# A change to a kernel

A Trainium2 kernel in Tile for eight cores. Each change is traced through the code before it is run; then its result is given, and at the end why.

## The inputs

From the reference program:

~~~python
kernel_name = 'mk_conv_seq_d2_conv_nchw512_0b164e'
~~~

The reference program's inputs, by name, type and shape, before any split over the cores:

~~~text
x: bfloat16 [8, 512, 32, 32]
L0_conv_gn_gamma: bfloat16 [512]
L0_conv_gn_beta: bfloat16 [512]
L0_conv_wq: bfloat16 [512, 512]
L0_conv_bq: bfloat16 [512]
L0_conv_wk: bfloat16 [512, 512]
L0_conv_bk: bfloat16 [512]
L0_conv_wv: bfloat16 [512, 512]
L0_conv_bv: bfloat16 [512]
L0_conv_wo: bfloat16 [512, 512]
L0_conv_bo: bfloat16 [512]
L0_conv_ln_gamma: bfloat16 [512]
L0_conv_ln_beta: bfloat16 [512]
L1_conv_gn_scale: bfloat16 [512]
L1_conv_gn_bias: bfloat16 [512]
L1_conv_qkv_w: bfloat16 [1536, 512]
L1_conv_qkv_b: bfloat16 [1536]
L1_conv_proj_w: bfloat16 [512, 512]
L1_conv_proj_b: bfloat16 [512]
~~~

## The kernel

This version passes the check below.

~~~python
import math
from collections import deque
import concourse.bass as bass
from concourse import mybir
from concourse.kernels.custom_comms.operand import get_peer_info
from concourse.libnrt import PhysicalAddress, logical_to_physical_core_id
from concourse.masks import make_identity
BF = mybir.dt.bfloat16
F32 = mybir.dt.float32
ALU = mybir.AluOpType
AF = mybir.ActivationFunctionType
ENG = mybir.EngineType
P = 128
C = 512
T = 1024
NT = C // P
RMIN, RMAX = math.exp(-64.0), math.exp(40.0)
GROUPS = [list(range(8))]
def _rsqrt(nc, small, dst, src):
    lnv = small.tile([P, dst.shape[1]], F32, name="lnv", bufs=4)
    nc.scalar.activation(out=lnv[:], in_=src, func=AF.Ln)
    nc.scalar.activation(out=dst, in_=lnv[:], func=AF.Exp, scale=-0.5)
def _mean_e2(nc, small, me, stats, ct, nchunk):
    mv = small.tile([P, 2], F32, name="mv", bufs=4)
    nc.vector.bn_aggr(out=mv[:], in_=stats[:, ct, 0:nchunk, :])
    nc.vector.tensor_copy(out=me[:, 0, ct:ct + 1], in_=mv[:, 0:1])
    nc.vector.scalar_tensor_tensor(out=me[:, 1, ct:ct + 1], in0=mv[:, 0:1], scalar=mv[:, 0:1], in1=mv[:, 1:2],
                                   op0=ALU.mult, op1=ALU.add)
def _gn_coef(nc, small, pg, gamma, beta):
    mu = small.tile([P, NT], F32, name="mu")
    nc.vector.tensor_copy(out=mu[:], in_=pg[:, 0, :])
    m2 = small.tile([P, NT], F32, name="m2")
    nc.vector.tensor_tensor(out=m2[:], in0=pg[:, 0, :], in1=mu[:], op=ALU.mult)
    ve = small.tile([P, NT], F32, name="ve")
    nc.vector.scalar_tensor_tensor(out=ve[:], in0=pg[:, 1, :], scalar=1e-5, in1=m2[:], op0=ALU.add, op1=ALU.subtract)
    rs = small.tile([P, NT], F32, name="rs")
    _rsqrt(nc, small, rs[:], ve[:])
    a = small.tile([P, NT], F32, name="ga")
    nc.vector.tensor_tensor(out=a[:], in0=rs[:], in1=gamma, op=ALU.mult)
    t = small.tile([P, NT], F32, name="gt")
    nc.vector.tensor_tensor(out=t[:], in0=mu[:], in1=a[:], op=ALU.mult)
    b = small.tile([P, NT], F32, name="gb")
    nc.vector.tensor_tensor(out=b[:], in0=beta, in1=t[:], op=ALU.subtract)
    return a, b
def input_shard_spec():
    return {}
def kernel(tc, ins, outs):
    nc = tc.nc
    out = outs[0]
    with tc.sbuf_pool(name="const", bufs=1) as const:
        with (
            tc.sbuf_pool(name="work", bufs=1) as work,
            tc.sbuf_pool(name="pp", bufs=9) as pp,
            tc.sbuf_pool(name="small", bufs=3) as small,
            tc.psum_pool(name="spool", bufs=3) as spool,
            tc.psum_pool(name="apool", bufs=1) as apool,
            tc.psum_pool(name="mpool", bufs=1) as mpool,
            tc.manual_schedule(engines={ENG.PE, ENG.Activation, ENG.Pool, ENG.DVE}),
        ):
            unsafe, shared = _emit(tc, nc, ins, out, const, work, pp, small, spool, apool, mpool)
        flag = nc.values_load(unsafe[0:1, 0:1], min_val=0, max_val=1)
        with tc.If(flag > 0):
            _careful(tc, nc, ins, out, *shared)
def _careful(tc, nc, ins, out, wT, cvec, cvec4, ident, gmat, e0, bo_row):
    xin = ins["x"].rearrange("b (ct p) h w -> b p ct (h w)", p=P)
    ov = out.rearrange("b (m p) h w -> b p m (h w)", p=P)
    with (
        tc.sbuf_pool(name="cwork", bufs=1) as work,
        tc.sbuf_pool(name="csmall", bufs=2) as small,
        tc.psum_pool(name="cs", bufs=2) as spool,
        tc.psum_pool(name="ct", bufs=1) as tpool,
        tc.psum_pool(name="ca", bufs=1) as apool,
        tc.psum_pool(name="cm", bufs=1) as mpool,
        tc.For_i(0, 8) as bi,
    ):
        xb = work.tile([P, NT, T], BF, name="cxb")
        nc.sync.dma_start(out=xb[:], in_=xin[bass.ds(bi, 1)].rearrange("b p ct t -> (b p) ct t"))
        x1 = work.tile([P, NT, T], BF, name="cx1")
        xn = work.tile([P, NT, T], BF, name="cxn")
        qt = work.tile([P, NT, T], BF, name="cqt")
        kt = work.tile([P, NT, T], BF, name="ckt")
        v = work.tile([P, 8, C], BF, name="cv")
        ctxT = work.tile([P, NT, T], BF, name="cctxT")
        o = work.tile([P, NT, T], BF, name="co")
        def layer(src, w, gamma, beta, biasq, biask, biasv, scale):
            stats = small.tile([P, NT, 2, 6], F32, name="cstats")
            me = small.tile([P, 2, NT], F32, name="cme")
            for ct in range(NT):
                for j in range(2):
                    nc.vector.bn_stats(out=stats[:, ct, j, :], in_=src[:, ct, j * 512:(j + 1) * 512])
                _mean_e2(nc, small, me, stats, ct, 2)
            pg = mpool.tile([P, 2, NT], F32, name="m")
            nc.tensor.matmul(pg[:], gmat[:].rearrange("p a b -> p (a b)"), me[:], start=True, stop=True)
            a, b = _gn_coef(nc, small, pg, gamma, beta)
            for ct in range(NT):
                nc.vector.tensor_scalar(out=xn[:, ct, :], in0=src[:, ct, :], scalar1=a[:, ct:ct + 1], scalar2=b[:, ct:ct + 1],
                                        op0=ALU.mult, op1=ALU.add)
            for dst, name, bias in ((qt, "q", biasq), (kt, "k", biask)):
                for p in range(NT):
                    ps = spool.tile([P, T], F32, name="cS")
                    for h in range(2):
                        for ct in range(NT):
                            nc.tensor.matmul(ps[:, h * 512:(h + 1) * 512], wT[name + w][:, ct, p * P:(p + 1) * P],
                                             xn[:, ct, h * 512:(h + 1) * 512], start=ct == 0, stop=ct == NT - 1)
                    nc.scalar.activation(out=dst[:, p, :], in_=ps[:], func=AF.Identity, bias=bias(p))
            for k in range(8):
                ps = mpool.tile([P, C], F32, name="m")
                for ct in range(NT):
                    nc.tensor.matmul(ps[:], xn[:, ct, k * P:(k + 1) * P], wT["v" + w][:, ct, :], start=ct == 0, stop=ct == NT - 1)
                nc.vector.tensor_copy(out=v[:, k, :], in_=ps[:])
            for t in range(8):
                pc = apool.tile([P, 8, 64], F32, name="cA")
                den = small.tile([P, 8, 1], F32, name="cden")
                for hd in range(8):
                    p, r = hd // 2, slice(hd % 2 * 64, hd % 2 * 64 + 64)
                    ps = spool.tile([P, T], F32, name="cS")
                    for h in range(2):
                        nc.tensor.matmul(ps[:, h * 512:(h + 1) * 512], qt[r, p, t * P:(t + 1) * P], kt[r, p, h * 512:(h + 1) * 512],
                                         start=True, stop=True, tile_position=(hd % 2 * 64, 0))
                    mx = small.tile([P, 1], F32, name="cmx")
                    nc.vector.tensor_reduce(out=mx[:], in_=ps[:], axis=mybir.AxisListType.X, op=ALU.max)
                    nm = small.tile([P, 1], F32, name="cnm")
                    nc.vector.tensor_scalar(out=nm[:], in0=mx[:], scalar1=-scale, scalar2=None, op0=ALU.mult)
                    pr = small.tile([P, T], BF, name="cP")
                    nc.scalar.activation(out=pr[:], in_=ps[:], func=AF.Exp, scale=scale, bias=nm[:], accum_out=den[:, hd, :])
                    pt = tpool.tile([P, 8, P], BF, name="cT")
                    for k in range(8):
                        nc.tensor.transpose(pt[:, k, :], pr[:, k * P:(k + 1) * P], ident[:])
                    prT = small.tile([P, 8, P], BF, name="cPT")
                    nc.vector.tensor_copy(out=prT[:], in_=pt[:])
                    for k in range(8):
                        nc.tensor.matmul(pc[:, hd, :], prT[:, k, :], v[:, k, hd * 64:(hd + 1) * 64],
                                         start=(k == 0 and hd == 0), stop=k == 7, skip_group_check=True)
                rd = small.tile([P, 8, 1], F32, name="crd")
                nc.vector.reciprocal(out=rd[:], in_=den[:])
                ctx = small.tile([P, 8, 64], BF, name="cctx")
                nc.vector.tensor_tensor(out=ctx[:], in0=pc[:], in1=rd[:].broadcast_to([P, 8, 64]), op=ALU.mult)
                pt = mpool.tile([P, NT, P], BF, name="m")
                for p in range(NT):
                    nc.tensor.transpose(pt[:, p, :], ctx[:, 2 * p:2 * p + 2, :].rearrange("p a b -> p (a b)"), ident[:])
                for p in range(NT):
                    nc.vector.tensor_scalar(out=ctxT[:, p, t * P:(t + 1) * P], in0=pt[:, p, :], scalar1=biasv(p), scalar2=None, op0=ALU.add)
        layer(xb, "0", cvec4("L0_conv_gn_gamma"), cvec4("L0_conv_gn_beta"), lambda p: cvec("L0_conv_bq", p),
              lambda p: cvec("L0_conv_bk", p), lambda p: cvec("L0_conv_bv", p), 64.0 ** -0.25)
        for ct in range(NT):
            nc.vector.tensor_scalar(out=xb[:, ct, :], in0=xb[:, ct, :], scalar1=cvec("L0_conv_ln_beta", ct), scalar2=None, op0=ALU.add)
        for t in range(8):
            ps = mpool.tile([P, C], F32, name="m")
            for ct in range(NT):
                nc.tensor.matmul(ps[:], ctxT[:, ct, t * P:(t + 1) * P], wT["o0"][:, ct, :], start=ct == 0, stop=False)
            nc.tensor.matmul(ps[:], e0[:], bo_row[:], start=False, stop=True)
            y = small.tile([P, C], BF, name="cy")
            st = small.tile([P, 6], F32, name="cst")
            nc.vector.bn_stats(out=st[:], in_=ps[:])
            mv = small.tile([P, 2], F32, name="cmv")
            nc.vector.bn_aggr(out=mv[:], in_=st[:])
            ve = small.tile([P, 1], F32, name="cve")
            nc.vector.tensor_scalar(out=ve[:], in0=mv[:, 1:2], scalar1=1e-5, scalar2=None, op0=ALU.add)
            rs = small.tile([P, 1], F32, name="crs")
            _rsqrt(nc, small, rs[:], ve[:])
            nc.vector.tensor_scalar(out=y[:], in0=ps[:], scalar1=mv[:, 0:1], scalar2=rs[:], op0=ALU.subtract, op1=ALU.mult)
            pt = mpool.tile([P, NT, P], BF, name="m")
            for ct in range(NT):
                nc.tensor.transpose(pt[:, ct, :], y[:, ct * P:(ct + 1) * P], ident[:])
            for ct in range(NT):
                nc.vector.scalar_tensor_tensor(out=x1[:, ct, t * P:(t + 1) * P], in0=pt[:, ct, :], scalar=cvec("L0_conv_ln_gamma", ct),
                                               in1=xb[:, ct, t * P:(t + 1) * P], op0=ALU.mult, op1=ALU.add)
        layer(x1, "1", cvec4("L1_conv_gn_scale"), cvec4("L1_conv_gn_bias"), lambda p: cvec("L1_conv_qkv_b", p),
              lambda p: cvec("L1_conv_qkv_b", 4 + p), lambda p: cvec("L1_conv_qkv_b", 8 + p), 0.125)
        for m in range(NT):
            for h in range(2):
                ps = mpool.tile([P, C], F32, name="m")
                for ct in range(NT):
                    nc.tensor.matmul(ps[:], wT["o1"][:, ct, m * P:(m + 1) * P], ctxT[:, ct, h * 512:(h + 1) * 512],
                                     start=ct == 0, stop=ct == NT - 1)
                nc.vector.scalar_tensor_tensor(out=o[:, m, h * 512:(h + 1) * 512], in0=ps[:], scalar=cvec("L1_conv_proj_b", m),
                                               in1=x1[:, m, h * 512:(h + 1) * 512], op0=ALU.add, op1=ALU.add)
        nc.sync.dma_start(out=ov[bass.ds(bi, 1)].rearrange("b p m t -> (b p) m t"), in_=o[:])
class Work:
    def __init__(self):
        self.items = []
        self.done = {}
        self.later = []
        self.g = 0
    def push(self, keys, fn, cost, deps=()):
        self.items.append((keys, fn, cost, [d if isinstance(d, tuple) and isinstance(d[1], int) and isinstance(d[0], tuple) else (d, 1) for d in deps]))
    def run(self, item, queued=True):
        if queued:
            self.items.remove(item)
        for key, _ in item[3]:
            self.need(key)
        item[1]()
        for key in item[0]:
            self.done[key] = self.g
    def need(self, key):
        while key not in self.done:
            item = next((i for i in self.items if key in i[0]), None)
            assert item is not None, key
            self.run(item)
    def fill(self, most):
        for item in self.items:
            if item[2] <= most and all(k in self.done and self.done[k] + d <= self.g for k, d in item[3]):
                self.run(item)
                return item[2]
        return 0.0
    def flush(self):
        due = [fn for g, fn in self.later if g <= self.g]
        self.later = [(g, fn) for g, fn in self.later if g > self.g]
        for fn in due:
            fn()
    def drain_before(self, t0):
        for item in list(self.items):
            if item in self.items and item[0][0][-1] != t0:
                self.run(item)
JOBS = [(p, t0, 256) for t0 in (0, 256, 512) for p in range(4)]
JOBS += [(p, t0, 128) for t0 in (768, 896) for p in range(4)]
LAST = 896
RANGES = [(0, 256), (256, 512), (512, 768), (768, 896), (896, 1024)]
def _job_start(t):
    return t // 2 * 256 if t < 6 else t * P
def _emit(tc, nc, ins, out, const, work, pp, small, spool, apool, mpool):
    xb = work.tile([P, NT, T], BF, name="xb")
    pid = nc.sync.partition_id()
    xin = ins["x"].rearrange("b (ct p) h w -> b ct p (h w)", p=P)
    for ct in range(NT):
        nc.sync.dma_start(out=xb[:, ct, :], in_=xin[bass.ds(pid, 1), ct].rearrange("b p t -> (b p) t"))
    wsrc = [
        ("q0", ins["L0_conv_wq"], 0), ("k0", ins["L0_conv_wk"], 0), ("v0", ins["L0_conv_wv"], 0), ("o0", ins["L0_conv_wo"], 0),
        ("q1", ins["L1_conv_qkv_w"], 0), ("k1", ins["L1_conv_qkv_w"], C), ("v1", ins["L1_conv_qkv_w"], 2 * C),
        ("o1", ins["L1_conv_proj_w"], 0),
    ]
    wT = {}
    for name, src, r0 in wsrc:
        wT[name] = const.tile([P, NT, C], BF, name="wT_" + name)
        for ct in range(NT):
            nc.sync.dma_start_transpose(out=wT[name][:, ct, :], in_=src[r0:r0 + C, ct * P:(ct + 1) * P])
    rows = [
        ("L0_conv_gn_gamma", 4), ("L0_conv_gn_beta", 4), ("L0_conv_bq", 4), ("L0_conv_bk", 4),
        ("L0_conv_bv", 4), ("L0_conv_ln_gamma", 4), ("L0_conv_ln_beta", 4),
        ("L1_conv_gn_scale", 4), ("L1_conv_gn_bias", 4), ("L1_conv_qkv_b", 12), ("L1_conv_proj_b", 4),
    ]
    nrow = sum(n for _, n in rows)
    vrows = [const.tile([16, P], BF, name="vrow0"), const.tile([nrow - 16, P], BF, name="vrow1")]
    col = {}
    r0 = 0
    nc.scalar.preload_act_table_set("natural_log_exp_and_others")
    ident = const.tile([P, P], BF, name="ident")
    make_identity(nc, ident[:])
    gmat = const.tile([P, 8, 16], F32, name="gmat")
    nc.gpsimd.memset(gmat[:], 1.0 / 16.0)
    nc.gpsimd.affine_select(out=gmat[:], in_=gmat[:], compare_op=ALU.is_ge, fill=0.0, base=0,
                            pattern=[[-16, 8], [0, 16]], channel_multiplier=1)
    nc.gpsimd.affine_select(out=gmat[:], in_=gmat[:], compare_op=ALU.is_ge, fill=0.0, base=15,
                            pattern=[[16, 8], [0, 16]], channel_multiplier=-1)
    for i, (name, n) in enumerate(rows):
        eng, part, off = (nc.scalar, vrows[0], 0) if i < 4 else (nc.gpsimd, vrows[1], 16)
        eng.dma_start(out=part[r0 - off:r0 - off + n, :], in_=ins[name].rearrange("(n p) -> n p", p=P))
        col[name] = r0
        r0 += n
    bo_row = const.tile([P, C], BF, name="bo_row")
    nc.vector.memset(bo_row[:], 0.0)
    nc.gpsimd.dma_start(out=bo_row[0:1, :], in_=ins["L0_conv_bo"].rearrange("(a n) -> a n", a=1))
    e0 = const.tile([P, P], BF, name="e0")
    nc.vector.memset(e0[:], 0.0)
    nc.vector.memset(e0[0:1, :], 1.0)
    gsum = const.tile([P, 8, 16], F32, name="gsum")
    nc.vector.tensor_scalar(out=gsum[:], in0=gmat[:], scalar1=1.0 / T, scalar2=None, op0=ALU.mult)
    cols = const.tile([P, nrow], F32, name="cols")
    def cvec(name, i):
        return cols[:, col[name] + i:col[name] + i + 1]
    def cvec4(name, off=0):
        return cols[:, col[name] + off:col[name] + off + 4]
    def ps_big():
        return spool.tile([P, 2, 512], F32, name="S")
    def ps_misc(shape, dt=F32):
        return mpool.tile(shape, dt, name="m")
    def warm(n):
        ps = ps_big()
        for i in range(n):
            nc.tensor.matmul(ps[:, i % 2, :], ident[:], bo_zero[:], start=True, stop=True)
    def load_cols(part):
        c0, n = (0, 16) if part == 0 else (16, nrow - 16)
        psv = ps_misc([P, n], BF)
        nc.tensor.transpose(psv[:], vrows[part][:], ident[0:n, 0:n])
        nc.vector.tensor_copy(out=cols[:, c0:c0 + n], in_=psv[:])
    def apply_gn(src, dst, a, b):
        for h in range(2):
            s, d = slice(h * 512, h * 512 + 512), dst[h]
            for ct in range(NT):
                if ct == 3:
                    nc.scalar.activation(out=d[:, ct, :], in_=src[:, ct, s], func=AF.Identity, scale=a[:, ct:ct + 1], bias=b[:, ct:ct + 1])
                else:
                    nc.vector.tensor_scalar(out=d[:, ct, :], in0=src[:, ct, s], scalar1=a[:, ct:ct + 1], scalar2=b[:, ct:ct + 1],
                                            op0=ALU.mult, op1=ALU.add)
    qk_tiles = {(n, p, h): work.tile([P, 512], BF, name=f"{n}t{p}{h}") for n in "qk" for p in range(NT) for h in range(2)}
    vx = [work.tile([P, 2, 8, 65], BF, name=f"vx{i}") for i in range(4)]
    for i in range(4):
        nc.vector.memset(vx[i][:, :, :, 64:65], 1.0)
    ctxT = {(p, t0): work.tile([P, nt], BF, name=f"ctxT{p}_{t0}") for p, t0, nt in JOBS}
    def ctx_cols(p, t):
        t0 = _job_start(t)
        return ctxT[p, t0][:, t * P - t0:(t + 1) * P - t0]
    rall = work.tile([P, 2, 64], F32, name="rall")
    mhalf = const.tile([P, 1], F32, name="mhalf")
    nc.vector.memset(mhalf[:], -0.5)
    bo_zero = const.tile([P, C], BF, name="bo_zero")
    nc.vector.memset(bo_zero[:], 0.0)
    def run_layer(xn, w, biasq, biask, biasv, scale, on_range, tail, after_qk):
        wk = Work()
        def qk(n, p, h, ps):
            for ct in range(NT):
                nc.tensor.matmul(ps, wT[n + w][:, ct, p * P:(p + 1) * P], xn[h][:, ct, :], start=ct == 0, stop=ct == NT - 1)
        def put(n, p, h, ps, on_act):
            o, bias = qk_tiles[n, p, h][:], biasq if n == "q" else biask
            if on_act:
                nc.scalar.activation(out=o, in_=ps, func=AF.Identity, bias=bias(p))
            else:
                nc.vector.tensor_scalar(out=o, in0=ps, scalar1=bias(p), scalar2=None, op0=ALU.add)
        def qk_item(n, p, h):
            def fn():
                ps = ps_misc([P, 512])
                qk(n, p, h, ps[:])
                put(n, p, h, ps[:], False)
            return fn
        def lead_qk(n, p, h, ps, on_act):
            qk(n, p, h, ps)
            put(n, p, h, ps, on_act)
            wk.done[(n, p, h)] = -9
        def lead_v(k2):
            ps = ps_big()
            for e in range(2):
                k = 2 * k2 + e
                for ct in range(NT):
                    nc.tensor.matmul(ps[:, e, :], xn[k // 4][:, ct, k % 4 * P:(k % 4 + 1) * P], wT["v" + w][:, ct, :], start=ct == 0, stop=ct == NT - 1)
            nc.vector.tensor_copy(out=vx[k2][:, :, :, 0:64], in_=ps[:].rearrange("p e (h d) -> p e h d", d=64))
        def ctx_item(parts):
            def fn():
                nt = parts[0][3]
                ps = (spool.tile([P, 4, 512], BF, name="S")[:, 0:len(parts), 0:nt] if parts[0][2] >= 768
                      else ps_misc([P, len(parts), nt], BF)[:])
                for n, (ctx, p, t0, _) in enumerate(parts):
                    for j in range(nt // P):
                        nc.tensor.transpose(ps[:, n, j * P:(j + 1) * P], ctx[:, 2 * j:2 * j + 2, :].rearrange("p a b -> p (a b)"), ident[:])
                for n, (_, p, t0, _) in enumerate(parts):
                    nc.vector.tensor_scalar(out=ctxT[p, t0][:], in0=ps[:, n, :], scalar1=biasv(p), scalar2=None, op0=ALU.add)
            return fn
        def push_qk(n, p, h):
            wk.push([(n, p, h)], qk_item(n, p, h), 1.0)
        for key in (("q", 1, 0), ("k", 1, 0), ("k", 1, 1), ("k", 2, 0), ("q", 2, 0), ("k", 2, 1), ("q", 3, 0), ("k", 3, 0), ("k", 3, 1)):
            push_qk(*key)
        for p in range(4):
            push_qk("q", p, 1)
        units = [(p, t0, nt, u) for p, t0, nt in JOBS for u in range(nt // 64)]
        n_units = len(units)
        ptile = {}
        acc = {}
        pend = []
        def emit_s(i):
            p, t0, nt, u = units[i]
            ne = 512 // nt
            wk.need(("q", p, t0 // 512))
            wk.need(("k", p, u * ne // 4))
            s = ps_big()
            for e in range(ne):
                for h in range(2):
                    k = ne * u + e
                    nc.tensor.matmul(s[:, h, e * nt:(e + 1) * nt], qk_tiles["k", p, k // 4][h * 64:(h + 1) * 64, k % 4 * P:(k % 4 + 1) * P],
                                     qk_tiles["q", p, t0 // 512][h * 64:(h + 1) * 64, t0 % 512:t0 % 512 + nt], start=True, stop=True,
                                     tile_position=(h * 64, 0), skip_group_check=True)
            pt = pp.tile([P, 2, 512], BF, name="pt")
            nc.scalar.activation(out=pt[:], in_=s[:], func=AF.Exp, scale=scale)
            ptile[i] = pt
        def emit_av(i):
            p, t0, nt, u = units[i]
            ne, nj = 512 // nt, nt // 64
            pt = ptile.pop(i)
            if u == 0:
                acc[0] = apool.tile([P, 4, 65], F32, name="acc")
            a = acc[0]
            for e in range(ne):
                k = ne * u + e
                for j in range(nj):
                    qc, h = j // 2, j % 2
                    c0 = e * nt + qc * P
                    nc.tensor.matmul(a[:, j, :], pt[:, h, c0:c0 + P], vx[k // 2][:, k % 2, 2 * p + h, :],
                                     start=(k == 0 and j == 0), stop=(k == 7), skip_group_check=True)
            if u == nj - 1:
                c0 = sum(m // 64 for _, _, m in JOBS[:JOBS.index((p, t0, nt))])
                r = rall[:, int(w), c0:c0 + nj].rearrange("p (a b) -> p a b", b=1)
                nc.vector.reciprocal(out=r, in_=a[:, 0:nj, 64:65])
                ctx = small.tile([P, 4, 64], BF, name="ctx", bufs=8)
                nc.vector.tensor_tensor(out=ctx[:, 0:nj, :], in0=a[:, 0:nj, 0:64], in1=r.broadcast_to([P, nj, 64]), op=ALU.mult)
                pend.append((ctx, p, t0, nt))
                if sum(x[3] for x in pend) == 512 or (t0 == LAST and p >= 2):
                    wk.done[("x", p, t0)] = wk.g
                    wk.push([("c", x[1], x[2]) for x in pend], ctx_item(pend[:]), 0.1 if t0 >= 768 else 0.25, [("x", p, t0)])
                    pend.clear()
                if p == 3:
                    if t0 < LAST:
                        on_range(wk, t0, t0 + nt)
        lead_qk("q", 0, 0, ps_misc([P, 512])[:], False)
        lead_qk("k", 0, 0, apool.tile([P, 512], F32, name="acc")[:], True)
        lead_qk("k", 0, 1, ps_misc([P, 512])[:], False)
        after_qk()
        emit_s(0)
        lead_v(0)
        for k2 in range(1, 4):
            emit_s(k2)
            wk.fill(1.0)
            lead_v(k2)
        emit_s(4)
        wk.fill(1.0)
        emit_s(5)
        ns, na = 6, 0
        while ns < n_units:
            wk.g += 1
            emit_s(ns)
            emit_s(ns + 1)
            ns += 2
            wk.flush()
            wk.fill(0.1)
            cheap = wk.fill(0.3)
            if ns < 12:
                wk.fill(1.0)
            lag = 6 if ns < 20 else 4 if ns < 36 else 2
            while ns - na > lag:
                emit_av(na)
                na += 1
            if cheap < 0.3:
                wk.fill(1.0)
        wk.g += 1
        wk.need(("c", 0, LAST))
        while na < n_units:
            emit_av(na)
            na += 1
        finish = tail(wk)
        wk.need(("c", 3, LAST))
        finish()
    stats0 = work.tile([P, NT, 2, 6], F32, name="stats0")
    me0 = work.tile([P, 2, NT], F32, name="me0")
    junk = work.tile([P, T], BF, name="junk")
    junk2 = work.tile([P, 256], BF, name="junk2")
    for ct in (2,):
        nc.scalar.activation(out=junk[:], in_=xb[:, ct, :], func=AF.Identity, scale=1.0 / T, accum_out=me0[:, 0, ct:ct + 1])
        nc.scalar.activation(out=junk[:], in_=xb[:, ct, :], func=AF.Square, scale=1.0 / 32.0, accum_out=me0[:, 1, ct:ct + 1])
    for ct in (0, 1, 3):
        for j in range(2):
            nc.vector.bn_stats(out=stats0[:, ct, j, :], in_=xb[:, ct, j * 512:(j + 1) * 512])
        _mean_e2(nc, small, me0, stats0, ct, 2)
    warm(10)
    load_cols(0)
    warm(6)
    xn = [work.tile([P, NT, 512], BF, name=f"xn{h}") for h in range(2)]
    gm = gmat[:].rearrange("p a b -> p (a b)")
    gs = gsum[:].rearrange("p a b -> p (a b)")
    pg = ps_misc([P, 2, NT])
    nc.tensor.matmul(pg[:], gm, me0[:], start=True, stop=True)
    warm(6)
    apply_gn(xb, xn, *_gn_coef(nc, small, pg, cvec4("L0_conv_gn_gamma"), cvec4("L0_conv_gn_beta")))
    xres = xb
    def after_qk0():
        load_cols(1)
        for ct in range(NT):
            nc.gpsimd.tensor_scalar(out=xres[:, ct, :], in0=xb[:, ct, :], scalar1=cvec("L0_conv_ln_beta", ct), scalar2=None, op0=ALU.add)
        n = every[tlast].shape[2]
        nc.gpsimd.memset(every[tlast][:, :, n - 2:n], 1.0)
    x1 = work.tile([P, NT, T], BF, name="x1")
    me1 = [work.tile([P, 2, NT], F32, name=f"me1_{i}") for i in range(len(RANGES))]
    ys = {}
    def proj0_item(wk, t):
        def fn():
            ps = ps_misc([P, 512])
            for ct in range(NT):
                nc.tensor.matmul(ps[:], ctx_cols(ct, t), wT["o0"][:, ct, :], start=ct == 0, stop=False)
            nc.tensor.matmul(ps[:], e0[:], bo_row[:], start=False, stop=True)
            z = small.tile([P, 512], BF, name="lz", bufs=3)
            nc.scalar.copy(out=z[:], in_=ps[:])
            st = small.tile([P, 6], F32, name="lst")
            nc.vector.bn_stats(out=st[:], in_=z[:])
            mv = small.tile([P, 2], F32, name="lmv")
            nc.vector.bn_aggr(out=mv[:], in_=st[:])
            rs = small.tile([P, 1], F32, name="lrs")
            ve = small.tile([P, 1], F32, name="lve")
            nc.vector.tensor_scalar(out=ve[:], in0=mv[:, 1:2], scalar1=1e-5, scalar2=None, op0=ALU.add)
            nc.gpsimd.tensor_tensor(out=rs[:], in0=ve[:], in1=mhalf[:], op=ALU.pow)
            y = small.tile([P, 512], BF, name="ly", bufs=6)
            ys[t] = y
            wk.later.append((wk.g + 2, lambda: nc.vector.tensor_scalar(out=y[:], in0=z[:], scalar1=mv[:, 0:1], scalar2=rs[:],
                                                                       op0=ALU.subtract, op1=ALU.mult)))
        return fn
    def ln0(t0, t1, end=False):
        n = (t1 - t0) // P
        i = RANGES.index((t0, t1))
        ps = ps_misc([P, NT, t1 - t0], BF)
        for ct in range(NT):
            for j in range(n):
                nc.tensor.transpose(ps[:, ct, j * P:(j + 1) * P], ys[t0 // P + j][:, ct * P:(ct + 1) * P], ident[:])
        def scale(c):
            nc.vector.scalar_tensor_tensor(out=x1[:, c, t0:t1], in0=ps[:, c, :], scalar=cvec("L0_conv_ln_gamma", c),
                                           in1=xres[:, c, t0:t1], op0=ALU.mult, op1=ALU.add, accum_out=me1[i][:, 0, c:c + 1])
        def square(c):
            if t0 >= 512:
                nc.scalar.activation(out=junk[:, 0:t1 - t0], in_=x1[:, c, t0:t1], func=AF.Square, accum_out=me1[i][:, 1, c:c + 1])
            else:
                nc.vector.scalar_tensor_tensor(out=junk2[:, 0:t1 - t0], in0=x1[:, c, t0:t1], scalar=1.0, in1=x1[:, c, t0:t1],
                                               op0=ALU.mult, op1=ALU.mult, accum_out=me1[i][:, 1, c:c + 1])
        def total():
            if i == 1:
                nc.vector.tensor_tensor(out=me1[0][:], in0=me1[0][:], in1=me1[1][:], op=ALU.add)
        if end:
            return [f for c in range(NT) for f in (lambda c=c: scale(c), lambda c=c: square(c))]
        return [lambda c=c: scale(c) for c in range(NT)] + [lambda c=c: square(c) for c in range(NT)] + [total]
    def ln0_item(wk, t0, t1):
        def fn():
            steps = ln0(t0, t1)
            for step in steps[:NT]:
                step()
            wk.later.extend((wk.g + (9 if t0 == 512 else 1), step) for step in steps[NT:])
        return fn
    def on_range0(wk, t0, t1):
        for t in range(t0 // P, t1 // P):
            wk.push([("p", t)], proj0_item(wk, t), 1.0, [("c", p, _job_start(t)) for p in range(4)])
        for a in range(t0, t1, 256):
            b = min(a + 256, t1)
            wk.push([("l", a)], ln0_item(wk, a, b), 0.3, [(("p", t), 3) for t in range(a // P, b // P)])
    def tail0(wk):
        wk.flush()
        wk.items = [i for i in wk.items if i[0] != [("l", 768)]]
        for _, square in wk.later:
            square()
        steps = ln0(768, LAST)
        for c in range(2):
            steps[c]()
            steps[NT + c]()
        pb = ps_big()
        ps = pb[:, 0, :]
        t = LAST // P
        nc.tensor.matmul(ps, e0[:], bo_row[:], start=True, stop=False)
        for ct in range(3):
            nc.tensor.matmul(ps, ctx_cols(ct, t), wT["o0"][:, ct, :], start=False, stop=False)
        def finish():
            nc.tensor.matmul(ps, ctx_cols(3, t), wT["o0"][:, 3, :], start=False, stop=True)
            warm(6)
            for c in range(2, NT):
                steps[c]()
                steps[NT + c]()
            st = small.tile([P, 6], F32, name="lst")
            nc.vector.bn_stats(out=st[:], in_=ps)
            mv = small.tile([P, 2], F32, name="lmv")
            nc.vector.bn_aggr(out=mv[:], in_=st[:])
            ve = small.tile([P, 1], F32, name="lve")
            nc.vector.tensor_scalar(out=ve[:], in0=mv[:, 1:2], scalar1=1e-5, scalar2=None, op0=ALU.add)
            rs = small.tile([P, 1], F32, name="lrs")
            _rsqrt(nc, small, rs[:], ve[:])
            for i in (2, 3):
                nc.vector.tensor_tensor(out=me1[0][:], in0=me1[0][:], in1=me1[i][:], op=ALU.add)
            y = small.tile([P, 512], BF, name="ly", bufs=6)
            nc.vector.tensor_scalar(out=y[:], in0=ps, scalar1=mv[:, 0:1], scalar2=rs[:], op0=ALU.subtract, op1=ALU.mult)
            ys[t] = y
            for step in ln0(LAST, T, end=True):
                step()
            warm(2)
        return finish
    ranges = RANGES[:3] + [(768, 1024)]
    tlast = ranges[-1][0]
    def width(t0, t1):
        return NT * (t1 - t0) + (2 if t0 == tlast else 0)
    def tokens(t, t0, t1):
        return t[:, 0:NT * (t1 - t0)].rearrange("p (m t) -> p m t", m=NT)
    every = {t0: work.tile([P, 7, width(t0, t1)], BF, name=f"every{t0}") for t0, t1 in ranges}
    ones = const.tile([P, 1], F32, name="ones")
    nc.vector.memset(ones[:], 1.0)
    unsafe = const.tile([1, 1], mybir.dt.int32, name="unsafe")
    run_layer(xn, "0", lambda p: cvec("L0_conv_bq", p), lambda p: cvec("L0_conv_bk", p), lambda p: cvec("L0_conv_bv", p),
              64.0 ** -0.25, on_range0, tail0, after_qk0)
    xn1 = xn
    pg = ps_misc([P, 2, NT])
    nc.tensor.matmul(pg[:], gs, me1[0][:], start=True, stop=False)
    nc.tensor.matmul(pg[:], gs, me1[-1][:], start=False, stop=True)
    warm(8)
    apply_gn(x1, xn1, *_gn_coef(nc, small, pg, cvec4("L1_conv_gn_scale"), cvec4("L1_conv_gn_bias")))
    ov = out.rearrange("b (m p) h w -> b p m (h w)", p=P)
    def own_flag(o):
        hi = small.tile([P, 1], F32, name="rhi")
        lo = small.tile([P, 1], F32, name="rlo")
        nc.vector.tensor_reduce(out=hi[:], in_=rall[:].rearrange("p a b -> p (a b)"), axis=mybir.AxisListType.X, op=ALU.max)
        nc.vector.tensor_reduce(out=lo[:], in_=rall[:].rearrange("p a b -> p (a b)"), axis=mybir.AxisListType.X, op=ALU.min)
        ok = small.tile([P, 1], F32, name="rok")
        nc.vector.tensor_scalar(out=ok[:], in0=hi[:], scalar1=RMAX, scalar2=None, op0=ALU.is_le)
        n = o.shape[1]
        nc.vector.scalar_tensor_tensor(out=o[:, n - 2:n], in0=lo[:].broadcast_to([P, 2]), scalar=RMIN, in1=ok[:].broadcast_to([P, 2]),
                                       op0=ALU.is_ge, op1=ALU.mult)
    def all_flags(o):
        n = o.shape[1]
        ok7 = small.tile([P, 1], F32, name="ok7")
        nc.vector.tensor_reduce(out=ok7[:], in_=every[tlast][:, :, n - 1], axis=mybir.AxisListType.X, op=ALU.min)
        ok8 = small.tile([P, 1], F32, name="ok8")
        nc.vector.tensor_tensor(out=ok8[:], in0=ok7[:], in1=o[:, n - 1:n], op=ALU.mult)
        ps = ps_misc([1, 1])
        nc.tensor.matmul(ps[:], ok8[:], ones[:], start=True, stop=True)
        nc.vector.tensor_scalar(out=unsafe[:], in0=ps[:], scalar1=127.5, scalar2=None, op0=ALU.is_lt)
    def chip_peer(arm, rank):
        node = arm.node_id_4
        return PhysicalAddress.from_phys(logical_to_physical_core_id(arm.logical - arm.logical % 8 + rank, node), node_id=node)
    with tc.collective(replica_groups=GROUPS, shared_outs=[every[t0][:] for t0, _ in ranges], sems=len(ranges)) as cc:
        def gather(o, t0, t1):
            i = ranges.index((t0, t1))
            for arm in tc.SwitchCoreId([ENG.Pool, ENG.SP], n=256):
                rank = arm.logical % 8
                if rank == 0:
                    if i == 0:
                        cc.wait_entry_barrier(synchronizes=[every[a][:] for a, _ in ranges])
                    inc = sum(get_peer_info(chip_peer(arm, r), arm.pa).peer_dma_mask.bit_count() for r in range(1, 8))
                    cc.wait_inc(cc.sems[i], inc, acquire=[every[t0][:]])
                    nc.sync.dma_start(out=ov[0, :, :, t0:t1], in_=tokens(o, t0, t1))
                    for b in range(1, 8):
                        nc.sync.dma_start(out=ov[b, :, :, t0:t1], in_=tokens(every[t0][:, b - 1, :], t0, t1))
                else:
                    to = get_peer_info(arm.pa, chip_peer(arm, 0))
                    cc.remote_dma(every[t0][:, rank - 1, :], o[:], remote_sem=cc.sems[i], pid=to.peer_pid,
                                  routing_id=to.peer_routing_id, dma_engine_mask=to.peer_dma_mask)
        pieces = {t0: work.tile([P, width(t0, t1)], BF, name=f"o{t0}") for t0, t1 in ranges}
        def piece(t0):
            r0, r1 = next(r for r in ranges if r[0] <= t0 < r[1])
            return pieces[r0], r0, r1, tokens(pieces[r0], r0, r1)
        def proj1_item(ms, t0, t1):
            def fn():
                n = t1 - t0
                o, r0, r1, view = piece(t0)
                ps = ps_misc([P, len(ms), n])
                for i, m in enumerate(ms):
                    for ct in range(NT):
                        nc.tensor.matmul(ps[:, i, :], wT["o1"][:, ct, m * P:(m + 1) * P], ctxT[ct, t0][:], start=ct == 0, stop=ct == NT - 1)
                for i, m in enumerate(ms):
                    nc.vector.scalar_tensor_tensor(out=view[:, m, t0 - r0:t1 - r0], in0=ps[:, i, :], scalar=cvec("L1_conv_proj_b", m),
                                                   in1=x1[:, m, t0:t1], op0=ALU.add, op1=ALU.add)
                if ms[-1] == 3 and t1 == r1:
                    gather(o, r0, r1)
            return fn
        def on_range1(wk, t0, t1):
            step = 512 // (t1 - t0)
            deps = [("c", p, s) for p in range(4) for _, s, _ in JOBS if t0 <= s < t1]
            for m in range(0, NT, step):
                wk.push([("p", m, t0)], proj1_item(list(range(m, m + step)), t0, t1), 1.0, deps)
        def tail1(wk):
            wk.drain_before(LAST)
            t0, t1 = RANGES[-1]
            n = t1 - t0
            o, r0, r1, view = piece(t0)
            pb = ps_big()
            ps = pb[:].rearrange("p a (b c) -> p (a b) c", c=n)
            per = 512 // n
            for ct in range(3):
                for m in range(NT):
                    nc.tensor.matmul(ps[:, m, :], wT["o1"][:, ct, m * P:(m + 1) * P], ctxT[ct, t0][:],
                                     start=(ct == 0 and m % per == 0), stop=False, skip_group_check=True)
            def finish():
                for m in range(NT):
                    nc.tensor.matmul(ps[:, m, :], wT["o1"][:, 3, m * P:(m + 1) * P], ctxT[3, t0][:], start=False, stop=True,
                                     skip_group_check=True)
                for m in range(NT):
                    nc.vector.scalar_tensor_tensor(out=view[:, m, t0 - r0:t1 - r0], in0=ps[:, m, :], scalar=cvec("L1_conv_proj_b", m),
                                                   in1=x1[:, m, t0:t1], op0=ALU.add, op1=ALU.add)
                own_flag(o)
                gather(o, r0, r1)
                all_flags(o)
            return finish
        run_layer(xn1, "1", lambda p: cvec("L1_conv_qkv_b", p), lambda p: cvec("L1_conv_qkv_b", 4 + p),
                  lambda p: cvec("L1_conv_qkv_b", 8 + p), 0.125, on_range1, tail1, lambda: None)
    return unsafe, (wT, cvec, cvec4, ident, gmat, e0, bo_row)
~~~

## The check

Each version is built for the chip and then run in the instruction-level simulator with its race detector on. The run must end, and the outputs must be finite and agree with the reference within bounds. A version can fail by a data race, a semaphore race, a deadlock, NaN or inf, wrong values, a read of memory that it has not written, or a refusal by the build. The simulator fills memory that was never written with NaN and refuses most reads of bytes that still belong to an earlier tile. Tile gives a tile its slot at its first write; tiles of one tag take their slots in the order in which the code first writes them, while other ready work may be reordered; a deadlock over slots is found when the kernel is built.

## Change 1, to the kernel above

~~~diff
--- before.py
+++ after.py
@@ -257,6 +257,9 @@
         eng.dma_start(out=part[r0 - off:r0 - off + n, :], in_=ins[name].rearrange("(n p) -> n p", p=P))
         col[name] = r0
         r0 += n
+    pb_row = const.tile([P, C], BF, name="pb_row")
+    nc.vector.memset(pb_row[:], 0.0)
+    nc.gpsimd.dma_start(out=pb_row[0:1, :], in_=ins["L1_conv_proj_b"].rearrange("(a n) -> a n", a=1))
     bo_row = const.tile([P, C], BF, name="bo_row")
     nc.vector.memset(bo_row[:], 0.0)
     nc.gpsimd.dma_start(out=bo_row[0:1, :], in_=ins["L0_conv_bo"].rearrange("(a n) -> a n", a=1))
@@ -426,7 +429,7 @@
             while ns - na > lag:
                 emit_av(na)
                 na += 1
-            if cheap < 0.3:
+            if cheap < 0.3 and (w == "0" or ns < n_units - 4):
                 wk.fill(1.0)
         wk.g += 1
         wk.need(("c", 0, LAST))
@@ -462,8 +465,7 @@
         load_cols(1)
         for ct in range(NT):
             nc.gpsimd.tensor_scalar(out=xres[:, ct, :], in0=xb[:, ct, :], scalar1=cvec("L0_conv_ln_beta", ct), scalar2=None, op0=ALU.add)
-        n = every[tlast].shape[2]
-        nc.gpsimd.memset(every[tlast][:, :, n - 2:n], 1.0)
+        nc.gpsimd.memset(every[tlast][:, :, :, 256:258], 1.0)
     x1 = work.tile([P, NT, T], BF, name="x1")
     me1 = [work.tile([P, 2, NT], F32, name=f"me1_{i}") for i in range(len(RANGES))]
     ys = {}
@@ -563,11 +565,9 @@
         return finish
     ranges = RANGES[:3] + [(768, 1024)]
     tlast = ranges[-1][0]
-    def width(t0, t1):
-        return NT * (t1 - t0) + (2 if t0 == tlast else 0)
-    def tokens(t, t0, t1):
-        return t[:, 0:NT * (t1 - t0)].rearrange("p (m t) -> p m t", m=NT)
-    every = {t0: work.tile([P, 7, width(t0, t1)], BF, name=f"every{t0}") for t0, t1 in ranges}
+    def row(t0, t1):
+        return t1 - t0 + (2 if t0 == tlast else 0)
+    every = {t0: work.tile([P, 7, NT, row(t0, t1)], BF, name=f"every{t0}") for t0, t1 in ranges}
     ones = const.tile([P, 1], F32, name="ones")
     nc.vector.memset(ones[:], 1.0)
     unsafe = const.tile([1, 1], mybir.dt.int32, name="unsafe")
@@ -580,62 +580,71 @@
     warm(8)
     apply_gn(x1, xn1, *_gn_coef(nc, small, pg, cvec4("L1_conv_gn_scale"), cvec4("L1_conv_gn_bias")))
     ov = out.rearrange("b (m p) h w -> b p m (h w)", p=P)
-    def own_flag(o):
+    ok_most = const.tile([P, 1], F32, name="ok_most")
+    def most_flags():
+        r = rall[:].rearrange("p a b -> p (a b)")[:, 0:126]
         hi = small.tile([P, 1], F32, name="rhi")
         lo = small.tile([P, 1], F32, name="rlo")
-        nc.vector.tensor_reduce(out=hi[:], in_=rall[:].rearrange("p a b -> p (a b)"), axis=mybir.AxisListType.X, op=ALU.max)
-        nc.vector.tensor_reduce(out=lo[:], in_=rall[:].rearrange("p a b -> p (a b)"), axis=mybir.AxisListType.X, op=ALU.min)
+        nc.vector.tensor_reduce(out=hi[:], in_=r, axis=mybir.AxisListType.X, op=ALU.max)
+        nc.vector.tensor_reduce(out=lo[:], in_=r, axis=mybir.AxisListType.X, op=ALU.min)
         ok = small.tile([P, 1], F32, name="rok")
         nc.vector.tensor_scalar(out=ok[:], in0=hi[:], scalar1=RMAX, scalar2=None, op0=ALU.is_le)
-        n = o.shape[1]
-        nc.vector.scalar_tensor_tensor(out=o[:, n - 2:n], in0=lo[:].broadcast_to([P, 2]), scalar=RMIN, in1=ok[:].broadcast_to([P, 2]),
-                                       op0=ALU.is_ge, op1=ALU.mult)
+        nc.vector.scalar_tensor_tensor(out=ok_most[:], in0=lo[:], scalar=RMIN, in1=ok[:], op0=ALU.is_ge, op1=ALU.mult)
+    def own_flag(o):
+        r = rall[:, 1, 62:64]
+        ok = small.tile([P, 2], F32, name="rok2")
+        nc.vector.tensor_scalar(out=ok[:], in0=r, scalar1=RMAX, scalar2=ok_most[:], op0=ALU.is_le, op1=ALU.mult)
+        nc.vector.scalar_tensor_tensor(out=o[:, NT - 1, 256:258], in0=r, scalar=RMIN, in1=ok[:], op0=ALU.is_ge, op1=ALU.mult)
     def all_flags(o):
-        n = o.shape[1]
         ok7 = small.tile([P, 1], F32, name="ok7")
-        nc.vector.tensor_reduce(out=ok7[:], in_=every[tlast][:, :, n - 1], axis=mybir.AxisListType.X, op=ALU.min)
+        nc.vector.tensor_reduce(out=ok7[:], in_=every[tlast][:, :, NT - 1, 256:258], axis=mybir.AxisListType.XY, op=ALU.min)
         ok8 = small.tile([P, 1], F32, name="ok8")
-        nc.vector.tensor_tensor(out=ok8[:], in0=ok7[:], in1=o[:, n - 1:n], op=ALU.mult)
+        nc.vector.tensor_tensor(out=ok8[:], in0=o[:, NT - 1, 256:257], in1=o[:, NT - 1, 257:258], op=ALU.mult)
+        nc.vector.tensor_tensor(out=ok8[:], in0=ok7[:], in1=ok8[:], op=ALU.mult)
         ps = ps_misc([1, 1])
         nc.tensor.matmul(ps[:], ok8[:], ones[:], start=True, stop=True)
         nc.vector.tensor_scalar(out=unsafe[:], in0=ps[:], scalar1=127.5, scalar2=None, op0=ALU.is_lt)
     def chip_peer(arm, rank):
         node = arm.node_id_4
         return PhysicalAddress.from_phys(logical_to_physical_core_id(arm.logical - arm.logical % 8 + rank, node), node_id=node)
-    with tc.collective(replica_groups=GROUPS, shared_outs=[every[t0][:] for t0, _ in ranges], sems=len(ranges)) as cc:
-        def gather(o, t0, t1):
-            i = ranges.index((t0, t1))
+    near = range(1, 4)
+    far = range(4, 8)
+    with tc.collective(replica_groups=GROUPS, shared_outs=[every[t0][:] for t0, _ in ranges], sems=len(ranges) + 1) as cc:
+        def gather(o, t0, t1, waits):
+            dst = every[t0]
             for arm in tc.SwitchCoreId([ENG.Pool, ENG.SP], n=256):
                 rank = arm.logical % 8
                 if rank == 0:
-                    if i == 0:
+                    if t0 == 0:
                         cc.wait_entry_barrier(synchronizes=[every[a][:] for a, _ in ranges])
-                    inc = sum(get_peer_info(chip_peer(arm, r), arm.pa).peer_dma_mask.bit_count() for r in range(1, 8))
-                    cc.wait_inc(cc.sems[i], inc, acquire=[every[t0][:]])
-                    nc.sync.dma_start(out=ov[0, :, :, t0:t1], in_=tokens(o, t0, t1))
+                    nc.sync.dma_start(out=ov[0, :, :, t0:t1], in_=o[:, :, 0:t1 - t0])
+                    for sem, ranks in waits:
+                        inc = sum(get_peer_info(chip_peer(arm, r), arm.pa).peer_dma_mask.bit_count() for r in ranks)
+                        cc.wait_inc(cc.sems[sem], inc, acquire=[dst[:, ranks[0] - 1:ranks[-1]]])
                     for b in range(1, 8):
-                        nc.sync.dma_start(out=ov[b, :, :, t0:t1], in_=tokens(every[t0][:, b - 1, :], t0, t1))
+                        nc.sync.dma_start(out=ov[b, :, :, t0:t1], in_=dst[:, b - 1, :, 0:t1 - t0])
                 else:
                     to = get_peer_info(arm.pa, chip_peer(arm, 0))
-                    cc.remote_dma(every[t0][:, rank - 1, :], o[:], remote_sem=cc.sems[i], pid=to.peer_pid,
+                    sem = next(s for s, ranks in waits if rank in ranks)
+                    cc.remote_dma(dst[:, rank - 1], o[:], remote_sem=cc.sems[sem], pid=to.peer_pid,
                                   routing_id=to.peer_routing_id, dma_engine_mask=to.peer_dma_mask)
-        pieces = {t0: work.tile([P, width(t0, t1)], BF, name=f"o{t0}") for t0, t1 in ranges}
+        pieces = {t0: work.tile([P, NT, row(t0, t1)], BF, name=f"o{t0}") for t0, t1 in ranges}
         def piece(t0):
             r0, r1 = next(r for r in ranges if r[0] <= t0 < r[1])
-            return pieces[r0], r0, r1, tokens(pieces[r0], r0, r1)
+            return pieces[r0], r0, r1
         def proj1_item(ms, t0, t1):
             def fn():
                 n = t1 - t0
-                o, r0, r1, view = piece(t0)
+                o, r0, r1 = piece(t0)
                 ps = ps_misc([P, len(ms), n])
                 for i, m in enumerate(ms):
                     for ct in range(NT):
                         nc.tensor.matmul(ps[:, i, :], wT["o1"][:, ct, m * P:(m + 1) * P], ctxT[ct, t0][:], start=ct == 0, stop=ct == NT - 1)
                 for i, m in enumerate(ms):
-                    nc.vector.scalar_tensor_tensor(out=view[:, m, t0 - r0:t1 - r0], in0=ps[:, i, :], scalar=cvec("L1_conv_proj_b", m),
+                    nc.vector.scalar_tensor_tensor(out=o[:, m, t0 - r0:t1 - r0], in0=ps[:, i, :], scalar=cvec("L1_conv_proj_b", m),
                                                    in1=x1[:, m, t0:t1], op0=ALU.add, op1=ALU.add)
                 if ms[-1] == 3 and t1 == r1:
-                    gather(o, r0, r1)
+                    gather(o, r0, r1, [(ranges.index((r0, r1)), range(1, 8))])
             return fn
         def on_range1(wk, t0, t1):
             step = 512 // (t1 - t0)
@@ -644,25 +653,30 @@
                 wk.push([("p", m, t0)], proj1_item(list(range(m, m + step)), t0, t1), 1.0, deps)
         def tail1(wk):
             wk.drain_before(LAST)
+            most_flags()
             t0, t1 = RANGES[-1]
             n = t1 - t0
-            o, r0, r1, view = piece(t0)
-            pb = ps_big()
-            ps = pb[:].rearrange("p a (b c) -> p (a b) c", c=n)
-            per = 512 // n
-            for ct in range(3):
-                for m in range(NT):
-                    nc.tensor.matmul(ps[:, m, :], wT["o1"][:, ct, m * P:(m + 1) * P], ctxT[ct, t0][:],
-                                     start=(ct == 0 and m % per == 0), stop=False, skip_group_check=True)
+            o, r0, r1 = piece(t0)
+            halves = [ps_big()[:, 0, 0:2 * n].rearrange("p (a b) -> p a b", b=n) for _ in range(2)]
+            for h, ps in enumerate(halves):
+                for i in range(2):
+                    m = 2 * h + i
+                    nc.tensor.matmul(ps[:, i, :], ident[:], x1[:, m, t0:t1], start=i == 0, stop=False, skip_group_check=True)
+                    nc.tensor.matmul(ps[:, i, :], pb_row[:, m * P:(m + 1) * P], e0[:], start=False, stop=False, skip_group_check=True)
+                    for ct in range(3):
+                        nc.tensor.matmul(ps[:, i, :], wT["o1"][:, ct, m * P:(m + 1) * P], ctxT[ct, t0][:],
+                                         start=False, stop=False, skip_group_check=True)
             def finish():
-                for m in range(NT):
-                    nc.tensor.matmul(ps[:, m, :], wT["o1"][:, 3, m * P:(m + 1) * P], ctxT[3, t0][:], start=False, stop=True,
-                                     skip_group_check=True)
-                for m in range(NT):
-                    nc.vector.scalar_tensor_tensor(out=view[:, m, t0 - r0:t1 - r0], in0=ps[:, m, :], scalar=cvec("L1_conv_proj_b", m),
-                                                   in1=x1[:, m, t0:t1], op0=ALU.add, op1=ALU.add)
+                for h in (1, 0):
+                    for i in range(2):
+                        m = 2 * h + i
+                        nc.tensor.matmul(halves[h][:, i, :], wT["o1"][:, 3, m * P:(m + 1) * P], ctxT[3, t0][:], start=False, stop=True,
+                                         skip_group_check=True)
                 own_flag(o)
-                gather(o, r0, r1)
+                nc.scalar.copy(out=o[:, 2:4, t0 - r0:t1 - r0], in_=halves[1])
+                nc.vector.tensor_copy(out=o[:, 0:2, t0 - r0:t1 - r0], in_=halves[0])
+                n = len(ranges)
+                gather(o, r0, r1, [(n - 1, near), (n, far)])
                 all_flags(o)
             return finish
         run_layer(xn1, "1", lambda p: cvec("L1_conv_qkv_b", p), lambda p: cvec("L1_conv_qkv_b", 4 + p),
~~~

### Trace

**1. Hunks, in order.**
- `pb_row`: new const tile [128,512] bf16, a memset on DVE and a Pool-queue DMA into row 0.
- The fill condition `w == "0" or ns < n_units - 4`: the late layer-1 fills are skipped.
- `after_qk0`: the memset now covers `every[tlast][:, :, :, 256:258]`.
- `row` replaces `width`/`tokens`. `every` becomes [P,7,NT,row] and `pieces` becomes [P,NT,row], with row 256, 256, 256, 258.
- `most_flags`, `own_flag`, `all_flags`: the flag is split and now lives in `o[:, NT-1, 256:258]`.
- `gather`: takes a `waits` list, has five semaphores, and issues the own store before the waits.
- `proj1_item`: writes `o[:, m, ...]` directly.
- `tail1`: two tag "S" tiles, with residual and bias added by matmul, then ACT and DVE copies.

**2. `pb_row`.** The memset to 0.0 comes first, then the DMA into `pb_row[0:1, :]`. These overlap, so Tile orders them, and all 512 columns of all 128 partitions are written. In the tail the stationary operand is `pb_row[:, m*P:(m+1)*P]` and the moving one is `e0[:]`, whose row 0 is 1 and the rest 0. The product at [c,t] is `pb_row[0, m*128+c]`, the bias of channel m*128+c. Both operands are bf16 with 128 partitions. The values and operands hold.

**3. Skipped fills.** Could an item never run? Items held back in layer 1 remain in `wk.items`. `wk.drain_before(LAST)` runs every item whose first key does not end in 896. The ("p",0,768) item has key end 768 and is run there, with its dependencies met through `need`. The same call covers a late ("p",m,512) item and its gather. The only leftover ends in 896 and is taken by `wk.need(("c", 3, LAST))`. Nothing is lost.

**4. `every` memset.** `every[tlast]` is [128,7,4,258], so the slice is [128,7,4,2]. `every` and `tlast` exist before `run_layer` calls `after_qk0`. On ranks 1 to 7, `all_flags` reads the local copy at row 3, columns 256:258, and this memset wrote those bytes. That read is covered. The memset writes `every` only, not `pieces`.

**5. Flag columns of `rall`.** Twelve jobs of 256 use 4 columns each, 48 in all. Eight jobs of 128 use 2 each, 16 in all. The layer total is 64, and the last job (p=3, t0=896) writes columns 62:64 of layer 1. `most_flags` takes flattened 0:126 and `own_flag` takes `rall[:, 1, 62:64]`, so all 128 are covered once. `tail(wk)` runs after `while na < n_units: emit_av(na)`, so every reciprocal has been emitted. `scalar2=ok_most[:]` is a [P,1] fp32 pointer, which the Trainium skill's VectorE page allows beside an immediate. `all_flags` reduces [P,7,2] over XY to [P,1], then multiplies the core's own two flags. The logic is sound.

**6. Tail PSUM.** Each half is `ps_big()[:, 0, 0:256]`, the first bank of a two-bank tile. For h=0, m=0 opens with start=True, which clears the bank's bits. m=1 opens with start=False on columns 128:256, whose bits are clear, so its identity matmul overwrites; the later ones add. By the Trainium skill's PSUM page this is the permitted idiom, with disjoint columns and one clear. h=1 uses another tile and so another bank. After the ct=3 matmuls, each element holds residual, bias and four products. `ident` against `x1[:, m, 896:1024]` yields x1 itself.

**7. Slots of tag "S".** There are three. The late order is two score tiles, the ctx tile for p=0..2, half 0, half 1, then the ctx tile for p=3. Half 0 and half 1 take the slots released by the two Exp reads. The last ctx tile reuses the first ctx tile's slot, released by its `ctxT` writes. Those writes precede the ct 0..2 matmuls and wait on nothing later. No cycle appears.

**8. Evacuation.** `nc.scalar.copy` reads half 1 and `nc.vector.tensor_copy` reads half 0: different banks, both into SBUF bf16. `n = len(ranges)` makes `n` local to `finish`, but `finish` does not use it earlier. Destination columns are 128:256 for m=2,3 and m=0,1. No fault here.

**9. Semaphores.** The first three gathers pass index 0, 1 or 2 with ranks 1 to 7. The last passes (3, ranks 1..3) and (4, ranks 4..7), and `sems=len(ranges) + 1` gives five. A sender picks the entry that contains its rank, and the receiver sums mask bits over the same ranks. The acquires are `dst[:, 0:3]` and `dst[:, 3:7]`, covering all seven. Every semaphore has one wait. The own store reads `o`, not `every`, so moving it ahead is harmless.

**10. What fills `pieces[768]`?** The shape is [128,4,258]. Writers:
- `proj1_item` with t0=768 writes `o[:, m, 0:128]` for m=0..3.
- The ACT copy writes `o[:, 2:4, 128:256]`.
- The DVE copy writes `o[:, 0:2, 128:256]`.
- `own_flag` writes `o[:, NT - 1, 256:258]`, row 3 only.

That leaves `o[:, 0:3, 256:258]`: six bf16 elements per partition with no writer. In the old layout, `width` put just two extra columns at the end of the whole row, and `own_flag` wrote both. The new `row` puts two extra columns on each of the four channel rows.

**11. Is that gap read?** On rank 0 the store reads `o[:, :, 0:t1 - t0]`, columns 0:256, and `all_flags` reads row 3 only, so neither touches it. On ranks 1 to 7 the line is `cc.remote_dma(dst[:, rank - 1], o[:], ...)`. The source is the entire [128,4,258] tile, so the DMA reads columns 256:258 of rows 0, 1 and 2. The tile is a single-use name in a bufs=1 pool and no line fills it beforehand. The six elements are never-written bytes, holding NaN in the simulator. This happens on each of the seven senders, on every schedule.

**12. Do the bytes spread?** They land in `every[768][:, b, 0:3, 256:258]` on rank 0, over the memset 1.0. The output stores skip columns 256:258 and the flag reduction takes row 3. Finite outputs would therefore result if the read were tolerated; the fault is the read itself.

**13. Weighing.** The arithmetic, PSUM groups, slots and semaphore counts hold as traced. The one fault is the last gather's whole-tile send, which reads six unwritten elements per partition on seven cores, regardless of schedule. The check names a read of unwritten memory as a failure. A report of NaN on the way is the nearest alternative, and a pass would require the remote DMA's source to go unchecked. The forecast is a read of never-written memory.

Verdict before the run: it reads memory that it has not written, or goes out of bounds (chance of passing: 17 in 100).

### Result

The version read memory that it had not written, or went out of bounds.

~~~text
concourse.bass_interp.WorkerFailure: Worker process crashed during simulation: 4 (exit code 1)
Worker 4 raised RuntimeError: Attempt to read data for sbuf tensor o768_1927 (id: 240) accessed memory that's partially uninitialized
~~~

## Trying a fix

Steps 10 and 11 found this. Tensor `o768_1927` is `pieces[768]`, and worker 4 is one of the seven senders whose `cc.remote_dma` reads all of `o[:]`, including the unwritten `[:, 0:3, 256:258]`. A repair must write those six elements per partition before the send.

~~~diff
--- before.py
+++ after.py
@@ -630,4 +630,5 @@
                                   routing_id=to.peer_routing_id, dma_engine_mask=to.peer_dma_mask)
         pieces = {t0: work.tile([P, NT, row(t0, t1)], BF, name=f"o{t0}") for t0, t1 in ranges}
+        nc.gpsimd.memset(pieces[tlast][:, 0:NT - 1, 256:258], 1.0)
         def piece(t0):
             r0, r1 = next(r for r in ranges if r[0] <= t0 < r[1])
~~~

The memset fills rows 0 to 2 of the flag columns. `own_flag` still writes row 3, and the projections and copies write columns 0:256, so the whole source is written before the last gather. No tile is added and no semaphore count changes. The remaining risk is a fault hidden behind this stop, in the two partial acquires or in the tail's PSUM halves, which the trace found sound. Chance of passing: 86 in 100.

The patched version passed the check.

The patched version passed, which confirms that the six unwritten pad elements were what stopped the run; it was not run on a chip. The patch ends the refused read by defining every byte sent. It changes no byte that an output or a flag uses, so it only satisfies the check and corrects no wrong value. It gives up none of the change and adds one Pool memset. "A repair must write those six elements" is false: sends row by row that left them out, with the counts waited for to match, would also do. The other pieces have no pad columns to mend.

## Why change 1 failed

The deciding rule is the check's: a `cc.remote_dma` that reads SBUF bytes that were never written is refused, whether or not anything uses the bytes. In the kernel before the change, `width` added two elements once, at the end of the whole row, and `own_flag` wrote both, so the whole-tile send read only written bytes.

On a chip the six stale elements would land in `every[768]`, rows 0 to 2, columns 256:258. The stores take `0:t1 - t0` (columns 0:256) and `all_flags` takes row `NT - 1`, so the code gives them no reader. Only the checker objects (chip not run).

The trace in hindsight. The forecast was right, and steps 10 and 11 decided it. Step 12, that the bytes reach no output, agrees with the slices.

Step 7's order recounts as stated: with `t0 == LAST and p >= 2`, the item forced by `("c", 0, LAST)` holds p=0..2, the two halves follow it, and the item for p=3 comes last.

The failing version had been built, which already settled the slots. The memory failure left the arithmetic and semaphores unsettled; the patched version, differing by the memset alone, passed and settles them for the simulator.

To carry over. When padding moves from the end of a tile into each of its rows, count the pad elements against their writers, and check every whole-tile read such as a remote send.
